# A change to a kernel

A Trainium2 kernel in raw Bass. Each change is traced through the code before it is run; then its result is given, and at the end why.

## The inputs

From the reference program:

~~~python
kernel_name = 'mk_adaln_d2_jaxref_r8_28c836'
~~~

The reference program's inputs, by name, type and shape:

~~~text
L0_attn_x: float32 [8, 256, 128]
L0_attn_w_qkv: float32 [384, 128]
L0_attn_w_gated: float32 [128, 128]
L0_attn_w_proj: float32 [128, 128]
L0_attn_gn_weight: float32 [128]
L0_attn_gn_bias: float32 [128]
L0_ffn_Wg: float32 [128, 8]
L0_ffn_W1: float32 [8, 128, 512]
L0_ffn_b1: float32 [8, 512]
L0_ffn_W2: float32 [8, 512, 128]
L0_ffn_b2: float32 [8, 128]
L0_c: float32 [8, 128]
L0_wmod: float32 [128, 768]
L1_attn_Wq: float32 [128, 128]
L1_attn_Wk: float32 [128, 128]
L1_attn_Wv: float32 [128, 128]
L1_attn_Wo: float32 [128, 128]
L1_ffn_router_w: float32 [8, 128]
L1_ffn_router_b: float32 [8]
L1_ffn_gate_w: float32 [8, 512, 128]
L1_ffn_up_w: float32 [8, 512, 128]
L1_ffn_down_w: float32 [8, 128, 512]
L1_c: float32 [8, 128]
L1_wmod: float32 [128, 768]
~~~

## The kernel

This version passes the check below. Parts that the changes do not touch are left out, as marked.

~~~python
from contextlib import ExitStack
import numpy as np
import concourse.bass as bass
from concourse import mybir
F32 = mybir.dt.float32
BF16 = mybir.dt.bfloat16
I32 = mybir.dt.int32
U32 = mybir.dt.uint32
ALU = mybir.AluOpType
ACT = mybir.ActivationFunctionType
AX_X = mybir.AxisListType.X
P = 128
NB, T, C = 8, 256, 128
H, HD = 16, 8
E, F = 8, 512
TOK = NB * T
NT = TOK // P
KT = T // P
FK = F // P
CHOICES = 2
TILES = (CHOICES * TOK + E * (P - 1)) // P
RING = 4
# ... lines 23 to 34 left out
CONST_COLS = [("ident", P), ("causal", P), ("same_head", P),
              ("head_avg", P), ("before", P), ("iota", P), ("expert_id", P), ("restart", P),
              ("quad", 4), ("den_rows", 8), ("stack_head", 1), ("steps128", 16), ("trash", TILES), ("tile_id", 32), ("pid1", 1)]
# ... lines 38 to 43 left out
def shape_constants():
# ... lines 45 to 67 left out
    put("den_rows", p[:, None] == 16 * np.arange(8)[None, :] + HD)
    put("stack_head", ((p - (P - 2 * H)) // 2)[:, None])
    put("before", p[:, None] < p[None, :])
    put("iota", p[None, :])
    put("expert_id", (p // NT)[None, :])
    put("restart", (p % NT != 0)[None, :])
    put("steps128", (P * np.arange(16))[None, :])
    put("trash", CHOICES * TOK + 1 + P * np.arange(TILES)[None, :] + p[:, None])
    put("tile_id", np.arange(2 * NT)[None, :])
    put("pid1", (p + 1)[:, None])
    return out.astype(np.float32), rotary.astype(np.float32)
def spread_rows(w):
# ... lines 80 to 85 stand in the diff
                     "mix3_", "mixed_x", "v_"), NB),
# ... lines 87 to 99 stand in the diff
def all_tiles(step):
    for n in range(TILES):
        step(n, n % RING, n // RING)
def split_layer(name):
    for at in (-1, -3):
        for base in (name[:at], name[:at - 1]):
            if base in LAYER0_TOTAL and name[at] in "01":
                return base, int(name[at]), name[at:][1:]
    return name, 0, ""
class Named(dict):
    def __init__(self, make):
        super().__init__()
# ... lines 112 to 115 left out
def at_least(eng, sem, count, base=0):
    if count > 0:
        eng.wait_ge(sem, count + base)
def cnt(b):
    return max(0, min(b + 1, NB))
def adaln_layers(nc, ins, out):
    ctx = ExitStack()
    with ctx:
        def sb(name, shape, dt=F32):
            return ctx.enter_context(nc.sbuf_tensor(name, [P] + shape, dt))
        def dram(name, shape, dt=F32):
            return nc.dram_tensor(name, shape, dt, kind="Internal").ap()
        handle = Named(lambda name: ctx.enter_context(nc.semaphore(name)))
        sem = Named(lambda name: handle["%s%s" % split_layer(name)[::2]])
        base = Named(lambda name: LAYER0_TOTAL[split_layer(name)[0]] * split_layer(name)[1]
                     if split_layer(name)[0] in LAYER0_TOTAL else 0)
# ... lines 132 to 143 left out
        tile_id_b = sb("tile_id_b", [CHOICES * NT], BF16)
# ... lines 145 to 154 left out
        b_now = sb("b_now", [RING, FK])
# ... lines 156 to 165 left out
        qk = sb("qk", [3, 2 * T])
# ... lines 167 to 195 left out
        weight = sb("weight", [CHOICES, NT])
        picked_b = sb("picked_b", [E, NT], BF16)
        tiles_before_b = sb("tiles_before_b", [E, NT], BF16)
        total_b = sb("total_b", [E], BF16)
# ... lines 200 to 203 left out
        slot = sb("slot", [CHOICES * NT])
        slot_i = sb("slot_i", [CHOICES * NT], I32)
        tile_i = sb("tile_i", [CHOICES * NT], I32)
        lane_i = sb("lane_i", [CHOICES * NT], I32)
        slot_tile = sb("slot_tile", [CHOICES * NT], BF16)
        slot_lane = sb("slot_lane", [CHOICES * NT], BF16)
        tile_exp_f = sb("tile_exp_f", [TILES])
        tile_exp = sb("tile_exp", [TILES], I32)
        ident_lo = sb("ident_lo", [TILES])
        ident_all = sb("ident_all", [TILES])
        empty = sb("empty", [TILES])
        empty_at = sb("empty_at", [TILES])
        wrap = sb("wrap", [TILES])
        src_f = sb("src_f", [TILES])
        src_row = sb("src_row", [TILES], U32)
        dst_row = sb("dst_row", [TILES], U32)
# ... lines 220 to 222 left out
        def guests(host, host_dt, layout):
# ... lines 224 to 230 left out
            for shape, dt in layout:
# ... lines 232 to 235 left out
                if len(shape) > 1:
                    names = [f"n{i}" for i in range(len(shape))]
                    v = v.rearrange(f"p ({' '.join(names)}) -> p {' '.join(names)}", **dict(zip(names, shape)))
# ... lines 239 to 248 left out
        y_mix, y_mix2, y_mix3, max_t, den_wide = guests(
            qk, F32, [([KT, C], F32)] * 3 + [([2, T], BF16), ([4, 8, 16], F32)])
# ... lines 251 to 256 left out
        w2_now, b2_now = guests(qk, F32, [([2, FK, C], F32), ([2, C], F32)])
        (y_pair,) = guests(rot, F32, [([2, CHOICES, KT, C], F32)])
        (last_pair,) = guests(stack_q[:, 0:2, :], BF16, [([CHOICES, NT, C], F32)])
        last_mix1, last_mix2, last_mix3 = guests(stack_k[:, 0:3, :], BF16, [([NT, C], F32)] * 3)
        (hot_vals,) = guests(parts, BF16, [([CHOICES * NT, 2, TILES], BF16)])
        (hot_lane,) = guests(rot, F32, [([4 * LANES, P], BF16)])
        hot_tile, ended = guests(rest, F32, [([CHOICES * NT, TILES], BF16), ([TILES, E], F32)])
        x_rows, y_rows, x_t, r_eq, r_idx, second, picked, upto = guests(
            probs, F32, [([RING, C], F32), ([RING, C], F32), ([2, P], F32)] + [([E, NT], F32)] * 5)
        B2, pick, place, place_c = guests(y_pad, F32, [([E, C], F32), ([CHOICES, E, NT], F32)] + [([E, NT], F32)] * 2)
        bank = [ctx.enter_context(nc.psum_tensor(f"bank{i}", [P, 512], F32)) for i in range(4)]
        pair = [ctx.enter_context(nc.psum_tensor(f"pair{i}", [P, 1024], F32)) for i in range(2)]
        P0, P1, P2, Y0 = bank
        HIDDEN = P1[:, :], P2[:, :]
        UP = Y0[:, :], pair[0][:, 0:512]
        Y_ROWS = pair[0][:, 512:512 + C], pair[1][:, 0:C]
# ... lines 273 to 279 stand in the diff
        block = ctx.enter_context(nc.Block())
        def exp_cells(g):
            s0, t0 = ((0, 0), (0, P), (P, P))[g % 3]
            return [(4 * (g // 3) + n, s0, t0, P) for n in range(4)]
        def is_diagonal(g):
            return g % 3 != 1
        def diagonals(b, g):
            return 8 * b + sum(is_diagonal(i) for i in range(g + 1))
        def half_bank(g):
            return pair[1][:, (g % 2) * 512:(g % 2 + 1) * 512]
        LAG = {0: dict(scores=1, back=2, route=3, last=4, logits=4), 1: dict(max_rows=2, mods=3, back=4, logits=5, last=5)}
        def stages(l, s):
            got = {"front": s, "next": s + 1} | {k: s - v for k, v in LAG[l].items()}
# ... lines 293 to 300 left out
        def _(sp):
# ... lines 302 to 318 left out
            def store_h(l, b):
                sp.wait_ge(sem[f"h_tok{l}"], base[f"h_tok{l}"] + 2 * (b + 1))
                sp.dma_start(h_d[l][b * T:(b + 1) * T, :].rearrange("(k p) c -> p k c", p=P), h_tok[:, b % 2])\
                  .then_inc(sem[f"h_stored{l}_{b % 2}"], 16)
            def store_parts(l, b):
                sp.wait_ge(sem[f"part3_{l}"], base[f"part3_{l}"] + b + 1)
                d = parts_d[l, b % 2]
                at_least(sp, sem[f"stacked{l}_{b % 2}"], 96 * (b // 2), base[f"stacked{l}_{b % 2}"])
                sp.dma_start(d.rearrange("a s d (h t) -> (d h) (a s) t", t=T),
                             parts[:, b % 2, :, :].rearrange("p a (s t) -> p (a s) t", s=2))\
                  .then_inc(sem[f"parts_out{l}_{b % 2}"], 16)
            def load_stacks(l, b):
                d = parts_d[l, b % 2]
                sp.wait_ge(sem[f"parts_out{l}_{b % 2}"], base[f"parts_out{l}_{b % 2}"] + 16 * (b // 2 + 1))
                if b == 0:
                    sp.wait_ge(sem["pv_0"], 4 * NB)
                    sp.wait_ge(sem["y_ps0"], TILES)
# ... lines 336 to 338 left out
                for k_part, n in ((0, 3), (1, 2), (2, 1)):
                    sp.dma_start(stack_q[row:row + n * HD, r, :], d[0:n, 0].rearrange("n d f -> d n f"))\
                      .then_inc(sem[f"stacked{l}_{b % 2}"], 16)
# ... lines 342 to 344 left out
                    sp.dma_start(stack_k[row:row + n * HD, r, :], k_src)\
                      .then_inc(sem[f"stacked{l}_{b % 2}"], 16)
                    row += n * HD
            def spread_heads():
                sp.wait_ge(sem["stack_heads"], 1)
                sp.wait_ge(sem["pv_0"], 4 * NB)
                sp.wait_ge(sem["y_ps0"], TILES)
                for r in range(STACKS):
                    sp.dma_start(stack_k[MAX_ROW:STACK_ROWS, r, :], stack_k[P - 2 * H:P, 0, :]).then_inc(sem["heads_spread"], 16)
            def stack_max(b):
                sp.wait_ge(sem["max_t"], b + 1)
                at_least(sp, sem["scores_exp"], SLOTS * cnt(b - STACKS))
# ... lines 357 to 371 stand in the diff
            def load_mod(l, b):
                at_least(sp, sem[f"h_tok{l}"], 2 * cnt(b - 4), base[f"h_tok{l}"])
                if b == 0:
                    sp.wait_ge(sem["mod_stored"], 16)
                    if l == 1:
                        sp.wait_ge(sem["h_tok0"], 2 * NB)
                sp.dma_start(mod_bc[:, b % 4, :].rearrange("p (k c) -> p k c", k=3),
                             mod_of(l, slice(2, 5), b).broadcast_to((P, 3, C))).then_inc(sem[f"mod_bc{b % 4}_{l}"], 16)
            def load_gb(l):
                if l == 1:
                    sp.wait_ge(sem["mix3_0"], NB)
                sp.dma_start(gb_bc[:, :, :], mod_of(l, 5, slice(0, NB)).broadcast_to((P, NB, C))).then_inc(sem[f"gb_bc{l}"], 16)
            sp.wait_ge(sem["mod_rows"], 1)
            sp.dma_start(mod_d, mod_rows[:, :]).then_inc(sem["mod_stored"], 16)
            for s in STEPS[0]:
                b = stages(0, s)
                if b["scores"] is not None:
                    load_mod(0, b["scores"])
                    if b["scores"] == 0:
                        load_gb(0)
                if b["route"] is not None:
                    store_h(0, b["route"])
            sp.wait_ge(sem["v_ps0"], NB)
            sp.dma_start(w_qk[:, :], ins["w_qk1"]).then_inc(sem["w1_in"], 16)
            sp.dma_start(w_v[:, :], ins["w_v1"]).then_inc(sem["w1_in"], 16)
# ... lines 397 to 409 stand in the diff
                    load_mod(1, b["mods"])
                if b["front"] is not None:
                    store_parts(1, b["front"])
                if b["max_rows"] is not None:
                    stack_max(b["max_rows"])
                if b["front"] is not None:
                    load_stacks(1, b["front"])
                if b["back"] is not None:
                    store_h(1, b["back"])
# ... lines 419 to 425 stand in the diff
                for a in range(CHOICES):
                    sp.dma_start(last_pair[:, a, h * n:(h + 1) * n, :], src[h, :, a]).then_inc(sem[f"last_in{h}"], 16)
            for b in range(NB):
                sp.wait_ge(sem["mixed_x1"], base["mixed_x1"] + b + 1)
                sp.dma_start(ov[:, b], X[:, b * KT:(b + 1) * KT, :]).then_inc(sem["stored"], 16)
            sp.wait_ge(sem["stored"], 16 * NB)
        @block.tensor
        def _(pe):
            def transpose_x(l, b):
                pe.wait_ge(sem[f"xh{l}_0"], base[f"xh{l}_0"] + 2 * (b + 1))
                if b == 0 and l == 0:
                    pe.wait_ge(sem["consts_in"], 16)
                for k in range(KT):
                    i = pe.transpose(P0[:, k * P:(k + 1) * P], xh[:, 0, b % 2, k], const("ident"))
# ... lines 440 to 488 left out
            def keys_to_tokens(b):
# ... lines 490 to 492 left out
                pe.transpose(P1[:, 0:P], qk[:, b % 3, T:T + P], const("ident")).then_inc(sem["k_tok_ps"], 1)
# ... lines 494 to 507 left out
            def average_heads(b):
# ... lines 509 to 511 left out
                pe.matmul(P2[:, 0:2], const("head_avg"), gn_mv[:, :], start=True, stop=True).then_inc(sem["gn_avg_ps"], 1)
# ... lines 513 to 524 left out
            def transpose_h2(l, b):
                pe.wait_ge(sem[f"h_tok{l}"], base[f"h_tok{l}"] + 2 * (b + 1))
                for k in range(KT):
                    i = pe.transpose(P0[:, k * P:(k + 1) * P], h_tok[:, b % 2, k], const("ident"))
# ... lines 529 to 544 left out
            for s in STEPS[0]:
# ... lines 546 to 560 left out
                if s == 0:
                    pe.wait_ge(sem["mod_t"], 8)
                    pe.transpose(P1[:, 0:P], mod_pad[:, :], const("ident")).then_inc(sem["mod_rows_ps"], 1)
# ... lines 564 to 598 left out
            def routing(l):
                pe.wait_ge(sem[f"picked_b{l}"], base[f"picked_b{l}"] + 1)
                pe.wait_ge(sem[f"tiles_before_b{l}"], base[f"tiles_before_b{l}"] + 1)
# ... lines 602 to 604 left out
                pe.matmul(P0[:, 0:P], before_b[:, :], flat(picked_b), start=True, stop=False)
                pe.matmul(P0[:, 0:P], ones_b[:, :], flat(tiles_before_b), start=False, stop=True)\
                  .then_inc(sem[f"ranks_ps{l}"], 1)
                pe.wait_ge(sem[f"total_b{l}"], base[f"total_b{l}"] + 1)
                pe.matmul(P1[:, 0:E], ones_b[:, :], total_b[:, :], start=True, stop=True).then_inc(sem[f"counts_ps{l}"], 1)
                pe.wait_ge(sem[f"hot_vals{l}"], base[f"hot_vals{l}"] + 2)
                for n in range(CHOICES * NT):
                    pe.wait_ge(sem[f"hot_lane{l}"], base[f"hot_lane{l}"] + n + 1)
                    pe.matmul(P2[:, 0:2 * TILES], hot_lane[:, n % (4 * LANES), :], hot_vals[:, n].rearrange("p a j -> p (a j)"),
                              start=(n == 0), stop=(n == CHOICES * NT - 1)).then_inc(sem[f"slot_ps{l}"], 1)
            def expert_tiles(l):
                def transpose_rows(n, r, uses):
                    pe.wait_ge(sem[f"gathered{r}_{l}"], base[f"gathered{r}_{l}"] + 16 * (uses + 1))
                    pe.transpose(P0[:, 0:P], x_rows[:, r, :], const("ident")).then_inc(sem[f"x_t_e_ps{l}"], 1)
                def first(n, r):
# ... lines 620 to 624 left out
                    for which, (banks, done) in enumerate(((HIDDEN, f"hidden_ps{l}"), (UP, "up_ps"))[:l + 1]):
# ... lines 626 to 629 left out
                        i.then_inc(sem[done], 1)
                def second(n, r):
                    at_least(pe, sem[f"y_rows{l}"], n - 1, base[f"y_rows{l}"])
# ... lines 633 to 640 left out
                def step(n, r, uses):
                    first(n, r)
                    if exists(n + 1):
                        transpose_rows(n + 1, (r + 1) % RING, uses + (r + 1) // RING)
                    if exists(n - 1):
                        second(n - 1, (r - 1) % RING)
                transpose_rows(0, 0, 0)
                all_tiles(step)
                second(TILES - 1, (TILES - 1) % RING)
# ... lines 650 to 702 left out
            def dens_by_token(b):
                pe.wait_ge(sem["softmax_y"], b + 1)
                for k in range(4):
                    i = pe.matmul(P1[:, 8 * k:8 * k + 8], y_keep[:, b % 2, k * P:(k + 1) * P], const("den_rows"),
                                  start=True, stop=True)
                i.then_inc(sem["den_ps"], 1)
            def spread_dens(b):
                pe.wait_ge(sem["den_wide"], b + 2)
                for k in range(4):
                    i = pe.matmul(P1[:, k * P:(k + 1) * P], den_wide[:, k].rearrange("p r x -> p (r x)"), const("ident"), start=True, stop=True)
# ... lines 713 to 759 left out
        def _(ve):
            def norm_stats(l, which, b):
                tag = f"{l}_{which}"
# ... lines 763 to 768 left out
                ve.tensor_scalar(var_eps[:, which, :], mv[:, which, :, 1], EPS, None, ALU.add).then_inc(sem[f"var{tag}"], 1)
            def norm_apply(l, which, b):
                tag = f"{l}_{which}"
# ... lines 772 to 776 left out
                for k in range(KT):
                    ve.tensor_scalar(xh[:, which, b % 2, k], X[:, b * KT + k, :], mv[:, which, k, 0:1], rstd[:, which, k:k + 1],
                                     ALU.subtract, ALU.mult).then_inc(sem[f"xh{tag}"], 1)
            def read_logits(l, b):
                ve.wait_ge(sem[f"logits_ps{l}"], base[f"logits_ps{l}"] + b + 1)
                dst = logits[:, :, b * KT:(b + 1) * KT].rearrange("p e k -> p k e")
                src = (P2, P1)[l][:, 0:KT * E].rearrange("p (k e) -> p k e", e=E)
                if l == 0:
                    ve.tensor_copy(dst, src).then_inc(sem[f"logits{l}"], 1)
                else:
                    ve.tensor_tensor(dst, src, router_b[:, :].unsqueeze(1).broadcast_to((P, KT, E)), ALU.add)\
                      .then_inc(sem[f"logits{l}"], 1)
            def add_to_x(l, b):
                ve.wait_ge(sem[f"out_ps{l}"], base[f"out_ps{l}"] + b + 1)
                xs = X[:, b * KT:(b + 1) * KT, :]
                ve.tensor_tensor(xs, P1[:, 0:T].rearrange("p (k c) -> p k c", k=KT), xs, ALU.add)\
                  .then_inc(sem[f"x_mid{l}"], 1)
            def mask_scores(b, g):
# ... lines 795 to 798 left out
                ve.tensor_tensor(probs[:, 2 * (g % 2):2 * (g % 2) + 2, :].rearrange("p a (n t) -> p (a n) t", t=P),
                                 pair[g % 2][:, :].rearrange("p (n t) -> p n t", t=P),
                                 const("causal").unsqueeze(1).broadcast_to((P, 8, P)), ALU.mult).then_inc(sem["masked"], 1)
            def group_stats(b):
# ... lines 803 to 808 left out
                ve.scalar_tensor_tensor(out=gn_mv[:, 1:2], in0=gn_mv[:, 0:1], scalar=gn_mv[:, 0:1], in1=gn_mv[:, 1:2],
                                        op0=ALU.mult, op1=ALU.add).then_inc(sem["gn_sq"], 1)
            def group_var(b):
                ve.wait_ge(sem["gn_avg"], b + 1)
                ve.scalar_tensor_tensor(out=gn_ve[:, 0:1], in0=gn_avg[:, 0:1], scalar=gn_avg[:, 0:1], in1=gn_avg[:, 1:2],
                                        op0=ALU.mult, op1=ALU.subtract).then_inc(sem["gn_neg"], 1)
                ve.wait_ge(sem["gn_neg"], b + 1)
                ve.tensor_scalar(gn_ve[:, 1:2], gn_ve[:, 0:1], -1.0, EPS, ALU.mult, ALU.add).then_inc(sem["gn_var"], 1)
            def group_apply(b):
# ... lines 818 to 820 left out
                ve.tensor_tensor(gn_ab[:, 0:1], gn_rstd[:, :], gn[:, 0:1], ALU.mult).then_inc(sem["gn_a"], 1)
                ve.wait_ge(sem["gn_a"], b + 1)
                ve.scalar_tensor_tensor(out=gn_ab[:, 1:2], in0=gn_avg[:, 0:1], scalar=gn_ab[:, 0:1], in1=gn[:, 1:2],
                                        op0=ALU.mult, op1=ALU.subtract).then_inc(sem["gn_b"], 1)
                ve.wait_ge(sem["gn_b"], b + 1)
                at_least(ve, sem["o_t0"], b)
                ve.tensor_scalar(y_n[:, :], y_t[:, b % 3, :], gn_ab[:, 0:1], gn_ab[:, 1:2], ALU.mult, ALU.subtract)\
                  .then_inc(sem["y_n"], 1)
            def rotate(b):
# ... lines 830 to 833 left out
                ve.tensor_tensor(rot[:, 0], P0[:, :], rotary[:, 0], ALU.mult).then_inc(sem["rot_a"], 1)
                ve.wait_ge(sem["qks_ps"], b + 1)
                ve.tensor_tensor(rot[:, 1], P1[:, :], rotary[:, 1], ALU.mult).then_inc(sem["rot_b"], 1)
            def mask_state(b):
# ... lines 838 to 840 left out
                ve.tensor_tensor(by_quad(state[:, :]), P0[:, 0:C].rearrange("p (j q e) -> p j q e", j=4, q=4),
                                 by_quad(const("same_head")), ALU.mult).then_inc(sem["state"], 1)
# ... lines 843 to 854 left out
            ve.tensor_scalar(ready[:, :, :, 1], raw[:, :, :, 1], 1.0, None, ALU.add).then_inc(sem["mod_t"], 1)
# ... lines 856 to 862 left out
            ve.tensor_tensor(pos, pos, up, ALU.mult).then_inc(sem["mod_t"], 1)
            ve.wait_ge(sem["mod_t"], 7)
            ve.tensor_tensor(ready[:, :, :, 2], pos, low, ALU.add).then_inc(sem["mod_t"], 1)
# ... lines 866 to 901 left out
            def routing(l):
                steps = routing_steps
                def done(i):
                    i.then_inc(sem["routing"], 1)
                    steps[0] += 1
                    ve.wait_ge(sem["routing"], steps[0])
# ... lines 908 to 913 left out
                ids = const("expert_id").rearrange("p (e i) -> p e i", e=E)
                for choice, (src, top) in enumerate(((L, r_max), (second[:, :, :], r_max2))):
                    if choice == 1:
                        done(ve.scalar_tensor_tensor(out=second[:, :, :], in0=pick[:, 0], scalar=-BIG, in1=L,
                                                     op0=ALU.mult, op1=ALU.add))
                    done(ve.tensor_reduce(top[:, :], by_tile(src), AX_X, ALU.max))
                    done(ve.tensor_tensor(r_eq[:, :, :], src, over_e(top[:, :]), ALU.is_equal))
                    done(ve.scalar_tensor_tensor(out=r_idx[:, :, :], in0=r_eq[:, :, :], scalar=-64.0, in1=ids,
                                                 op0=ALU.mult, op1=ALU.add))
                    done(ve.tensor_reduce(r_min[:, :], by_tile(r_idx[:, :, :]), AX_X, ALU.min))
                    done(ve.tensor_tensor(pick[:, choice], r_idx[:, :, :], over_e(r_min[:, :]), ALU.is_equal))
                ve.tensor_tensor(gap[:, :], r_max2[:, :], r_max[:, :], ALU.subtract).then_inc(sem[f"gap{l}"], 1)
                done(ve.tensor_tensor(picked[:, :, :], pick[:, 0], pick[:, 1], ALU.add))
                ve.tensor_copy(picked_b[:, :, :], picked[:, :, :]).then_inc(sem[f"picked_b{l}"], 1)
                flat = lambda t: t[:, :, :].rearrange("p e i -> p (e i)")
                done(ve.tensor_tensor_scan(flat(upto), const("restart"), flat(picked), 0.0, ALU.mult, ALU.add))
                ve.tensor_tensor(tiles_before_b[:, :, :], upto[:, :, :], picked[:, :, :], ALU.subtract)\
                  .then_inc(sem[f"tiles_before_b{l}"], 1)
                ve.tensor_copy(total_b[:, :], upto[:, :, NT - 1]).then_inc(sem[f"total_b{l}"], 1)
                ve.wait_ge(sem[f"counts_ps{l}"], base[f"counts_ps{l}"] + 1)
                done(ve.tensor_tensor(over[:, :, :], P1[:, 0:E].unsqueeze(2).broadcast_to((P, E, 16)),
                                      const("steps128").unsqueeze(1).broadcast_to((P, E, 16)), ALU.is_gt))
                done(ve.tensor_reduce(n_tiles[:, :], over[:, :, :], AX_X, ALU.add))
                done(ve.tensor_tensor_scan(tile_end[:, :], ones[:, 0:E], n_tiles[:, :], 0.0, ALU.mult, ALU.add))
                done(ve.tensor_tensor(tile_start[:, :], tile_end[:, :], n_tiles[:, :], ALU.subtract))
                ve.wait_ge(sem[f"ranks_ps{l}"], base[f"ranks_ps{l}"] + 1)
                done(ve.scalar_tensor_tensor(out=place[:, :, :], in0=tile_start[:, :].unsqueeze(2).broadcast_to((P, E, NT)),
                                             scalar=float(P), in1=P0[:, 0:P].rearrange("p (e i) -> p e i", e=E),
                                             op0=ALU.mult, op1=ALU.add))
                for choice in range(CHOICES):
                    done(ve.tensor_tensor(place_c[:, :, :], pick[:, choice], place[:, :, :], ALU.mult))
                    done(ve.tensor_reduce(slot[:, choice * NT:(choice + 1) * NT], by_tile(place_c[:, :, :]), AX_X, ALU.add))
                done(ve.tensor_copy(slot_i[:, :], slot[:, :]))
                ve.tensor_scalar(tile_i[:, :], slot_i[:, :], 7, None, ALU.logical_shift_right).then_inc(sem[f"gap{l}"], 1)
                done(ve.tensor_scalar(lane_i[:, :], slot_i[:, :], P - 1, None, ALU.bitwise_and))
                ve.wait_ge(sem[f"gap{l}"], base[f"gap{l}"] + 2)
                ve.tensor_copy(slot_tile[:, :], tile_i[:, :]).then_inc(sem[f"gap{l}"], 1)
                done(ve.tensor_copy(slot_lane[:, :], lane_i[:, :]))
                ve.wait_ge(sem[f"gap{l}"], base[f"gap{l}"] + 3)
                i = (ve.tensor_tensor(hot_tile[:, :, :], slot_tile[:, :].unsqueeze(2).broadcast_to((P, CHOICES * NT, TILES)),
                                      iota_b[:, 0:TILES].unsqueeze(1).broadcast_to((P, CHOICES * NT, TILES)),
# ... lines 955 to 957 left out
                ve.tensor_scalar(hot_vals[:, :, 0, :], hot_tile[:, :, :], const("pid1"), None, ALU.mult)\
                  .then_inc(sem[f"hot_vals{l}"], 1)
                for n in range(0, CHOICES * NT, LANES):
                    at_least(ve, sem[f"slot_ps{l}"], n - 3 * LANES, base[f"slot_ps{l}"])
                    ve.tensor_tensor(hot_lane[:, n % (4 * LANES):n % (4 * LANES) + LANES, :],
                                     iota_b[:, :].unsqueeze(1).broadcast_to((P, LANES, P)),
                                     slot_lane[:, n:n + LANES].unsqueeze(2).broadcast_to((P, LANES, P)), ALU.is_equal)\
                      .then_inc(sem[f"hot_lane{l}"], LANES)
                done(ve.tensor_tensor(ended[:, :, :], tile_end[:, :].unsqueeze(1).broadcast_to((P, TILES, E)),
                                      const("iota")[:, 0:TILES].unsqueeze(2).broadcast_to((P, TILES, E)), ALU.is_le))
                done(ve.tensor_reduce(tile_exp_f[:, :], ended[:, :, :], AX_X, ALU.add))
                ve.tensor_scalar(tile_exp[:, :], tile_exp_f[:, :], float(E - 1), None, ALU.min).then_inc(sem[f"tile_exp{l}"], 1)
                ve.wait_ge(sem[f"slot_ps{l}"], base[f"slot_ps{l}"] + CHOICES * NT)
                done(ve.tensor_copy(ident_lo[:, :], P2[:, 0:TILES]))
                done(ve.scalar_tensor_tensor(out=ident_all[:, :], in0=P2[:, TILES:2 * TILES], scalar=float(P), in1=ident_lo[:, :],
                                             op0=ALU.mult, op1=ALU.add))
                done(ve.tensor_scalar(wrap[:, :], ident_all[:, :], TOK + 0.5, -float(TOK), ALU.is_gt, ALU.mult))
# ... lines 975 to 984 stand in the diff
                ve.tensor_tensor(weight[:, 1, :], gap_exp[:, :], weight[:, 0, :], ALU.mult).then_inc(sem[f"weights{l}"], 1)
            def expert_tiles(l):
                def copy_second(n, r):
                    e = ve.value_load(tile_exp[0:1, bass.ds(n, 1)], min_val=0, max_val=E - 1)
                    ve.tensor_copy(w2_now[:, r % 2], W2[:, bass.ds(e, 1), :, :].rearrange("p e k c -> p (e k) c"))\
                      .then_inc(sem[f"w2_now{l}"], 1)
                    if l == 0:
                        ve.tensor_copy(b2_now[:, r % 2, :], B2[:, bass.ds(e, 1), :]).then_inc(sem["w2_now0"], 1)
# ... lines 993 to 999 stand in the diff
                    else:
                        ve.tensor_copy(y_rows[:, r, :], Y_ROWS[r % 2]).then_inc(sem["y_rows1"], 1)
                def step(n, r, uses):
                    at_least(ve, sem[f"y_ps{l}"], n - 1, base[f"y_ps{l}"])
                    if l == 0:
                        ve.wait_ge(sem["w_now0"], 2 * n + 2)
                        ve.wait_ge(sem["hidden_ps0"], n + 1)
                        for k in range(FK // 2):
                            i = ve.tensor_scalar(hid_t[:, r % 2, k * P:(k + 1) * P], HIDDEN[r % 2][:, k * P:(k + 1) * P],
                                                 b_now[:, r, k:k + 1], 0.0, ALU.add, ALU.max)
                        i.then_inc(sem["hid_t0"], 1)
                    else:
                        ve.wait_ge(sem["act_hid1"], base["act_hid1"] + n + 1)
                        ve.wait_ge(sem["up_ps"], n + 1)
                        ve.tensor_tensor(hid_t[:, r % 2, :], UP[r % 2], hid_g[:, r % 2, :], ALU.mult).then_inc(sem["hid_t1"], 1)
                    if exists(n - 1):
                        keep_rows(n - 1, (r - 1) % RING, uses - (r == 0))
                    if l == 0:
                        at_least(ve, sem["y_rows0"], n)
                    if exists(n + 1):
                        copy_second(n + 1, r + 1)
                ve.wait_ge(sem[f"tile_exp{l}"], base[f"tile_exp{l}"] + 1)
# ... lines 1022 to 1024 left out
                keep_rows(TILES - 1, (TILES - 1) % RING, (TILES - 1) // RING)
            def mix(l, b):
                for k in range(KT):
                    ve.wait_ge(sem[f"mix1_{l}"], base[f"mix1_{l}"] + 2 * b + k + 1)
                    at_least(ve, sem[f"mix3_{l}"], b, base[f"mix3_{l}"])
                    ve.scalar_tensor_tensor(out=y_mix2[:, k, :], in0=y_pair[:, b % 2, 1, k],
                                            scalar=weight[:, 1, b * KT + k:b * KT + k + 1], in1=y_mix[:, k, :],
                                            op0=ALU.mult, op1=ALU.add).then_inc(sem[f"mixed{l}"], 1)
            def mix_into_x(l, b):
                ve.wait_ge(sem[f"mix3_{l}"], base[f"mix3_{l}"] + b + 1)
                xs = X[:, b * KT:(b + 1) * KT, :]
                ve.tensor_tensor(xs, xs, y_mix3[:, :, :], ALU.add).then_inc(sem[f"mixed_x{l}"], 1)
# ... lines 1037 to 1049 left out
            def split_max(b):
# ... lines 1051 to 1053 left out
                ve.tensor_scalar(hi, row_max[:, :, :], -1.0, None, ALU.mult).then_inc(sem["max_hi"], 1)
                ve.wait_ge(sem["max_hi"], b + 1)
                ve.scalar_tensor_tensor(out=lo, in0=row_max[:, :, :], scalar=-1.0, in1=hi, op0=ALU.mult, op1=ALU.subtract)\
# ... lines 1057 to 1063 left out
                at_least(ve, sem["den_wide"], b + 1)
                ve.reciprocal(den_inv[:, :, :].rearrange("p k r -> p (k r)"), P1[:, 0:32]).then_inc(sem["den_inv"], 1)
            def divide(b):
                ve.wait_ge(sem["spread_ps"], b + 1)
                at_least(ve, sem["out_ps1"], b, base["out_ps1"])
                ve.tensor_tensor(o_wide[:, :, :].rearrange("p a t -> p (a t)"), y_keep[:, b % 2, :], P1[:, :], ALU.mult)\
# ... lines 1070 to 1112 left out
            for b in range(NB + 2):
                if b < NB:
                    for k in range(KT):
                        i = b * KT + k
                        ve.wait_ge(sem["mix1_1"], base["mix1_1"] + i + 1)
                        ve.scalar_tensor_tensor(out=last_mix2[:, i, :], in0=last_pair[:, 1, i, :], scalar=weight[:, 1, i:i + 1],
                                                in1=last_mix1[:, i, :], op0=ALU.mult, op1=ALU.add).then_inc(sem["mixed1"], 1)
                if b >= 2:
                    xs = slice((b - 2) * KT, (b - 1) * KT)
                    ve.wait_ge(sem["mix3_1"], base["mix3_1"] + b - 1)
                    ve.tensor_tensor(X[:, xs, :], X[:, xs, :], last_mix3[:, xs, :], ALU.add).then_inc(sem["mixed_x1"], 1)
        @block.scalar
        def _(act):
# ... lines 1126 to 1132 left out
            def split_heads(b):
                act.wait_ge(sem["qk0"], b + 1)
                at_least(act, sem["scores0"], 4 * cnt(b - 2))
                for j in range(4):
                    i = act.activation(q_heads[b % 2][:, j, :], qk[:, b % 3, 0:T], ACT.Copy, scale=const("quad")[:, j:j + 1])
                i.then_inc(sem["q_heads"], 1)
            def first_part(l, b):
                at_least(act, sem[f"parts_out{l}_{b % 2}"], 16 * (b // 2), base[f"parts_out{l}_{b % 2}"])
# ... lines 1141 to 1199 left out
            def expert_tiles(l):
# ... lines 1201 to 1203 left out
                def copy_first(n, r, e):
                    if l == 0:
                        act.copy(b_now[:, r, :], B1[:, bass.ds(e, 1), :].rearrange("p e k -> p (e k)")).then_inc(sem["w_now0"], 1)
                        act.copy(w_now[:, r % 2, 0, :], W1[:, bass.ds(e, 1), :].rearrange("p e f -> p (e f)"))\
                           .then_inc(sem["w_now0"], 1)
                    else:
                        act.copy(w_now[:, r % 2, 0, :], W1[:, bass.ds(e, 1), :].rearrange("p e f -> p (e f)"))\
                           .then_inc(sem["w_now1"], 1)
                        act.copy(w_now[:, r % 2, 1, :], W_up[:, bass.ds(e, 1), :].rearrange("p e f -> p (e f)"))\
                           .then_inc(sem["w_now1"], 1)
                def expert_of(n):
                    return act.value_load(tile_exp[0:1, bass.ds(n, 1)], min_val=0, max_val=E - 1)
                def step(n, r, uses):
# ... lines 1217 to 1231 left out
                    if exists(n + 2):
                        copy_first(n + 2, (r + 2) % RING, e)
                act.wait_ge(sem[f"tile_exp{l}"], base[f"tile_exp{l}"] + 1)
                act.wait_ge(sem[f"experts{l}_in"], 16 * (2 * E + 2 * (l == 0)))
                if l == 1:
                    act.wait_ge(sem["up_in"], 16 * E)
                for n in range(2):
                    copy_first(n, n, expert_of(n))
                    if n == 0:
                        keep_x_t(0, 0)
                all_tiles(step)
            def gap_exp_of(l):
# ... lines 1244 to 1250 stand in the diff
                    act.activation(y_mix[:, k, :], y_pair[:, b % 2, 0, k], ACT.Copy, scale=weight[:, 0, b * KT + k:b * KT + k + 1])\
                       .then_inc(sem[f"mix1_{l}"], 1)
            act.wait_ge(sem["scores0"], 4 * NB)
            b2 = ins["b2"].rearrange("(a e) c -> a (e c)", a=1)
            act.dma_start(B2[:, :, :].rearrange("p e c -> p (e c)"), b2.broadcast_to((P, E * C))).then_inc(sem["experts0_in"], 16)
            gap_exp_of(0)
            expert_tiles(0)
            act.wait_ge(sem["y_ps0"], TILES)
            act.wait_ge(sem["w_now0"], 2 * TILES)
            act.wait_ge(sem["w2_now0"], 2 * TILES)
            for s in STEPS[1]:
                b = stages(1, s)
# ... lines 1263 to 1297 left out
                            act.wait_ge(sem["den_wide"], 1)
                        act.copy(den_wide[:, :, :, 0:HD].rearrange("p k r x -> p (k r) x"),
                                 den_inv[:, :, :].rearrange("p k r -> p (k r)").unsqueeze(2).broadcast_to((P, 32, HD)))\
                           .then_inc(sem["den_wide"], 1)
# ... lines 1302 to 1322 left out
        def _(gp):
            def inverse_root(l, which, b):
                gp.wait_ge(sem[f"var{l}_{which}"], base[f"var{l}_{which}"] + b + 1)
                gp.tensor_tensor(rstd[:, which, :], var_eps[:, which, :], half_neg[:, :], ALU.pow)\
                  .then_inc(sem[f"rstd{l}_{which}"], 1)
            def modulate_rows(l, b):
                gp.wait_ge(sem[f"xh{l}_1"], base[f"xh{l}_1"] + 2 * (b + 1))
                gp.wait_ge(sem[f"mod_bc{b % 4}_{l}"], base[f"mod_bc{b % 4}_{l}"] + 16 * (b // 4 + 1))
                wide = lambda k: mod_bc[:, b % 4, k * C:(k + 1) * C].unsqueeze(1).broadcast_to((P, KT, C))
                at_least(gp, sem[f"h_stored{l}_{b % 2}"], 16 * (b // 2), base[f"h_stored{l}_{b % 2}"])
                at_least(gp, sem[f"h2_ps{l}"], cnt(b - 2), base[f"h2_ps{l}"])
                gp.tensor_tensor(h_tmp[:, :, :], xh[:, 1, b % 2], wide(2), ALU.mult).then_inc(sem[f"h_mul{l}"], 1)
                gp.wait_ge(sem[f"h_mul{l}"], base[f"h_mul{l}"] + b + 1)
                gp.tensor_tensor(h_tok[:, b % 2], h_tmp[:, :, :], wide(1), ALU.add).then_inc(sem[f"h_tok{l}"], 2)
            def scale_w_out(l, b):
# ... lines 1338 to 1341 left out
                gp.wait_ge(sem[f"mod_bc{b % 4}_{l}"], base[f"mod_bc{b % 4}_{l}"] + 16 * (b // 4 + 1))
                if l == 0:
                    at_least(gp, sem["out_ps0"], cnt(b - 2))
                    gp.tensor_tensor(w_out[:, b % 2, :], w_proj[:, :], mod_bc[:, b % 4, 0:C], ALU.mult).then_inc(sem["w_out0"], 1)
                else:
                    at_least(gp, sem["out_ps1"], b, base["out_ps1"])
                    gp.tensor_tensor(w_out_wide[:, :, :], w_proj_wide[:, :, :],
                                     mod_bc[:, b % 4, 0:C].unsqueeze(1).broadcast_to((P, 2, C)), ALU.mult).then_inc(sem["w_out1"], 1)
# ... lines 1350 to 1359 left out
            for dst, name in ((before_b, "before"), (iota_b, "iota"), (ident_b, "ident"), (tile_id_b, "tile_id")):
                gp.tensor_copy(dst[:, :], const(name)).then_inc(sem["bf16_consts"], 1)
# ... lines 1362 to 1365 left out
            gp.tensor_scalar(stack_k[:, 0, :].rearrange("p (h t) -> p h t", h=H),
                             const("iota")[:, 0:H].unsqueeze(2).broadcast_to((P, H, T)), const("stack_head"), None, ALU.is_equal).then_inc(sem["stack_heads"], 1)
            for s in STEPS[0]:
# ... lines 1369 to 1374 left out
                if a is not None:
# ... lines 1376 to 1378 left out
                    gp.tensor_tensor(qk[:, a % 3, :], rot[:, 0], rot[:, 1], ALU.add).then_inc(sem["qk0"], 1)
                if z is not None:
# ... lines 1381 to 1383 left out
                    gp.tensor_tensor(o_t[:, z % 2, :], y_n[:, :], sgate[:, z % 6, :], ALU.mult).then_inc(sem["o_t0"], 1)
# ... lines 1385 to 1390 left out
            def expert_tiles(l):
                def gather(n):
                    at_least(gp, sem[f"x_t_e_ps{l}"], n - RING + 1, base[f"x_t_e_ps{l}"])
                    gp.indirect_dma_start(out=x_rows[:, n % RING, :], out_offset=None, in_=h_d[l],
                                          in_offset=bass.IndirectOffsetOnAxis(ap=src_row[:, n:n + 1], axis=0))\
                      .then_inc(sem[f"gathered{n % RING}_{l}"], 16)
                def scatter(n):
                    gp.wait_ge(sem[f"y_rows{l}"], base[f"y_rows{l}"] + n + 1)
                    gp.indirect_dma_start(out=ye_d[l], out_offset=bass.IndirectOffsetOnAxis(ap=dst_row[:, n:n + 1], axis=0),
                                          in_=y_rows[:, n % RING, :], in_offset=None)\
                      .then_inc(sem[f"scattered{n % RING}_{l}"], 16)
                gp.wait_ge(sem[f"gap{l}"], base[f"gap{l}"] + 4)
                gp.tensor_tensor(hot_vals[:, :, 1, :], hot_tile[:, :, :],
                                 tile_id_b[:, :].unsqueeze(2).broadcast_to((P, CHOICES * NT, TILES)), ALU.mult)\
                  .then_inc(sem[f"hot_vals{l}"], 1)
                gp.wait_ge(sem[f"src_row{l}"], base[f"src_row{l}"] + 1)
                for r in range(2):
# ... lines 1408 to 1418 stand in the diff
                gp.wait_ge(sem[f"mixed{l}"], base[f"mixed{l}"] + 2 * (b + 1))
                at_least(gp, sem[f"mixed_x{l}"], b, base[f"mixed_x{l}"])
                gp.tensor_tensor(y_mix3[:, :, :], y_mix2[:, :, :], gb_bc[:, b, :].unsqueeze(1).broadcast_to((P, KT, C)),
                                 ALU.mult).then_inc(sem[f"mix3_{l}"], 1)
            expert_tiles(0)
            for r in range(4):
                gp.memset(v_packed[r][:, :, :], 1.0).then_inc(sem["v_ones"], 1)
            gp.memset(den_wide[:, :, :, :], 1.0).then_inc(sem["den_wide"], 1)
            gp.wait_ge(sem["v_ones"], 4)
            for r in range(4):
                gp.memset(v_packed[r].rearrange("p k (q x) -> p (k q) x", q=8)[:, :, 16:32], 0.0).then_inc(sem["v_ones"], 1)
            for s in STEPS[1]:
# ... lines 1431 to 1440 stand in the diff
                        cells = probs[:, i % 4, :].rearrange("p (n t) -> p n t", t=P)
                        gp.affine_select(out=cells, in_=cells, compare_op=ALU.is_ge, fill=0.0, base=0,
                                         pattern=[[0, 4], [1, P]], channel_multiplier=-1)\
                          .then_inc(sem["probs_causal"], 1)
                    if g == 1 and n is not None and n > 0:
                        inverse_root(1, 0, n)
                    if g == 2 and z is not None:
                        scale_w_out(1, z)
                    if g == 5 and a is not None:
                        third_part(1, a)
                    if g == 7 and 0 <= s and s + 2 < NB:
                        mix3(0, s + 2)
# ... lines 1453 to 1458 left out
            for b in range(NB):
                rows = slice(b * KT, (b + 1) * KT)
                gp.wait_ge(sem["mixed1"], base["mixed1"] + 2 * (b + 1))
                gp.tensor_tensor(last_mix3[:, rows, :], last_mix2[:, rows, :],
                                 gb_bc[:, b, :].unsqueeze(1).broadcast_to((P, KT, C)), ALU.mult).then_inc(sem["mix3_1"], 1)
# ... lines 1464 to 1501 left out
~~~

## The check

Each version is built for the chip and then run in the instruction-level simulator with its race detector on. The run must end, and the outputs must be finite and agree with the reference within bounds. A version can fail by a data race, a semaphore race, a deadlock, NaN or inf, wrong values, a read of memory that it has not written, or a refusal by the build. The simulator fills memory that was never written with NaN and refuses most reads of bytes that still belong to an earlier tile.

## Change 1, to the kernel above

~~~diff
--- before.py
+++ after.py
@@ -80,6 +80,8 @@
     out = np.zeros((2, 4, 2, 16, C), w.dtype)
     out[:, :, :, 0:HD] = w.reshape(2, 2, 4, HD, C).transpose(0, 2, 1, 3, 4)
     return out.reshape(2 * P, C)
+def uses_of(r):
+    return (TILES - r + RING - 1) // RING
 LAYER0_TOTAL = {
     **dict.fromkeys(("x_t_ps", "h_t", "v_ps", "x_mid", "out_ps", "w_out", "o_t", "h_mul",
                      "h2_ps", "h2_t", "logits_ps", "logits", "qk_ps", "var", "rstd",
@@ -87,13 +89,13 @@
     **dict.fromkeys(("stats", "mv", "xh", "h_tok", "mix1_", "mixed"), 2 * NB),
     **dict.fromkeys(("x_t", "x_t_e_ps", "hidden_ps", "act_hid", "hid_t", "y_ps", "y_rows"), TILES),
     "w_now": 2 * TILES, "w2_now": 2 * TILES,
-    **{f"{way}{r}": 16 * ((TILES - r + RING - 1) // RING) for way in ("gathered", "scattered") for r in range(RING)},
-    **dict.fromkeys(("ranks_ps", "counts_ps", "total_b", "picked_b", "tiles_before_b", "src_row", "dst_row", "tile_exp",
+    **{f"gathered{r}": 16 * uses_of(r) for r in range(RING)},
+    **dict.fromkeys(("ranks_ps", "counts_ps", "total_b", "picked_b", "tiles_before_b", "src_row", "tile_exp",
                      "gap_exp", "weights"), 1),
     "gap": 4,
     "pv_": 4 * NB, "slot_ps": CHOICES * NT, "hot_lane": CHOICES * NT, "hot_vals": 2, "gb_bc": 16,
     **{f"mod_bc{r}": 16 * NB // 4 for r in range(4)},
-    "h_stored": 16 * NB // 2, "pair_in": 32 * NB // 2,
+    "h_stored": 16 * NB // 2, "pair_in": 64 * NB // 2,
 }
 def exists(n):
     return 0 <= n < TILES
@@ -273,7 +275,7 @@
         parts_d = dram("parts_d", [2, 2, PARTS, 2, HD, H * T], BF16)
         mod_d = dram("mod_d", [P, C])
         h_d = [dram(f"h_d{l}", [TOK, C]) for l in range(2)]
-        ye_d = [dram(f"ye_d{l}", [CHOICES * TOK + TILES * P, C]) for l in range(2)]
+        ye_d = [dram("ye_d0", [TILES * P, C]), dram("ye_d1", [CHOICES * TOK + TILES * P, C])]
         def const(name):
             a, b = CONST_AT[name]
             return consts[:, a:b]
@@ -357,15 +359,10 @@
                 sp.dma_start(stack_q[MAX_ROW:STACK_ROWS, b % STACKS, :].rearrange("p (h t) -> p h t", h=H),
                              max_t[0:2 * H, b % 2, :].unsqueeze(1).broadcast_to((2 * H, H, T)))\
                   .then_inc(sem[f"max_in{b % 2}"], 16)
-            def load_pair(l, b):
-                if b == 0:
-                    for r in range(RING):
-                        sp.wait_ge(sem[f"scattered{r}_{l}"],
-                                   base[f"scattered{r}_{l}"] + LAYER0_TOTAL[f"scattered{r}"])
-                at_least(sp, sem[f"mixed{l}"], 2 * cnt(b - 2), base[f"mixed{l}"])
-                src = ye_d[l][0:CHOICES * TOK, :].rearrange("(a b k p) c -> b p a k c", a=CHOICES, k=KT, p=P)[b]
-                for a in range(CHOICES):
-                    sp.dma_start(y_pair[:, b % 2, a], src[:, a]).then_inc(sem[f"pair_in{l}_{b % 2}"], 16)
+            def store_tiles():
+                for n in range(TILES):
+                    sp.wait_ge(sem["y_rows0"], n + 1)
+                    sp.dma_start(ye_d[0][n * P:(n + 1) * P, :], y_rows[:, n % RING, :]).then_inc(sem[f"tile_out{n % RING}"], 16)
             def mod_of(l, kinds, b):
                 rows = mod_d[0:2 * 6 * NB, :].rearrange("(l k b) c -> l k b c", l=2, k=6)
                 return rows[l:l + 1, kinds, b, :]
@@ -397,13 +394,9 @@
             sp.wait_ge(sem["w_out0"], NB)
             sp.wait_ge(sem["o_t0"], NB)
             sp.dma_start(w_proj_wide[:, :, :], ins["w_proj1"].rearrange("(a p) c -> p a c", a=2)).then_inc(sem["w1_in"], 16)
+            store_tiles()
             for s in STEPS[1]:
                 b = stages(1, s)
-                if s == -1:
-                    load_pair(0, 0)
-                    load_pair(0, 1)
-                elif s + 2 < NB:
-                    load_pair(0, s + 2)
                 if s == -1:
                     spread_heads()
                 if b["mods"] is not None:
@@ -419,7 +412,7 @@
             load_gb(1)
             ov = out.rearrange("b (k p) c -> p b k c", p=P)
             for r in range(RING):
-                sp.wait_ge(sem[f"scattered{r}_1"], base[f"scattered{r}_1"] + LAYER0_TOTAL[f"scattered{r}"])
+                sp.wait_ge(sem[f"scattered{r}_1"], 16 * uses_of(r))
             n = NT // LAST_LOADS
             src = ye_d[1][0:CHOICES * TOK, :].rearrange("(a h i p) c -> h p a i c", a=CHOICES, h=LAST_LOADS, p=P)
             for h in range(LAST_LOADS):
@@ -975,10 +968,11 @@
                 done(ve.scalar_tensor_tensor(out=src_f[:, :], in0=wrap[:, :], scalar=-1.0, in1=ident_all[:, :],
                                              op0=ALU.add, op1=ALU.add))
                 ve.tensor_scalar(src_row[:, :], src_f[:, :], 0.0, None, ALU.max).then_inc(sem[f"src_row{l}"], 1)
-                done(ve.tensor_scalar(empty[:, :], ident_all[:, :], 0.5, None, ALU.is_lt))
-                done(ve.tensor_tensor(empty_at[:, :], empty[:, :], const("trash"), ALU.mult))
-                ve.scalar_tensor_tensor(out=dst_row[:, :], in0=empty_at[:, :], scalar=-1.0, in1=ident_all[:, :],
-                                        op0=ALU.add, op1=ALU.add).then_inc(sem[f"dst_row{l}"], 1)
+                if l == 1:
+                    done(ve.tensor_scalar(empty[:, :], ident_all[:, :], 0.5, None, ALU.is_lt))
+                    done(ve.tensor_tensor(empty_at[:, :], empty[:, :], const("trash"), ALU.mult))
+                    ve.scalar_tensor_tensor(out=dst_row[:, :], in0=empty_at[:, :], scalar=-1.0, in1=ident_all[:, :],
+                                            op0=ALU.add, op1=ALU.add).then_inc(sem[f"dst_row{l}"], 1)
                 ve.wait_ge(sem[f"gap_exp{l}"], base[f"gap_exp{l}"] + 1)
                 done(ve.tensor_scalar(gap_den[:, :], gap_exp[:, :], 1.0, None, ALU.add))
                 done(ve.reciprocal(weight[:, 0, :], gap_den[:, :]))
@@ -993,7 +987,7 @@
                 def keep_rows(n, r, uses):
                     if l == 0:
                         ve.wait_ge(sem["w2_now0"], 2 * n + 2)
-                    at_least(ve, sem[f"scattered{r}_{l}"], 16 * uses, base[f"scattered{r}_{l}"])
+                    at_least(ve, sem[(f"tile_out{r}", f"scattered{r}_1")[l]], 16 * uses)
                     ve.wait_ge(sem[f"y_ps{l}"], base[f"y_ps{l}"] + n + 1)
                     if l == 0:
                         ve.tensor_tensor(y_rows[:, r, :], Y_ROWS[r % 2], b2_now[:, r % 2, :], ALU.add).then_inc(sem["y_rows0"], 1)
@@ -1244,7 +1238,7 @@
                 act.wait_ge(sem[f"gap{l}"], base[f"gap{l}"] + 1)
                 act.activation(gap_exp[:, :], gap[:, :], ACT.Exp).then_inc(sem[f"gap_exp{l}"], 1)
             def mix1(l, b):
-                act.wait_ge(sem[f"pair_in{l}_{b % 2}"], base[f"pair_in{l}_{b % 2}"] + 32 * (b // 2 + 1))
+                act.wait_ge(sem[f"pair_in{l}_{b % 2}"], base[f"pair_in{l}_{b % 2}"] + 64 * (b // 2 + 1))
                 act.wait_ge(sem[f"weights{l}"], base[f"weights{l}"] + 1)
                 for k in range(KT):
                     at_least(act, sem[f"mixed{l}"], 2 * (b - 1) + k + 1, base[f"mixed{l}"])
@@ -1408,11 +1402,25 @@
                     gp.wait_ge(sem[f"h_stored{l}_{r}"], base[f"h_stored{l}_{r}"] + 16 * (NB // 2))
                 for n in range(RING):
                     gather(n)
-                gp.wait_ge(sem[f"dst_row{l}"], base[f"dst_row{l}"] + 1)
+                if l == 1:
+                    gp.wait_ge(sem["dst_row1"], base["dst_row1"] + 1)
                 for n in range(TILES):
                     if n + RING < TILES:
                         gather(n + RING)
-                    scatter(n)
+                    if l == 1:
+                        scatter(n)
+                if l == 0:
+                    gp.wait_ge(sem["y_rows0"], TILES)
+            def gather_pair(b, i):
+                a, k = i // KT, i % KT
+                if b == 0 and i == 0:
+                    for r in range(RING):
+                        gp.wait_ge(sem[f"tile_out{r}"], 16 * uses_of(r))
+                at_least(gp, sem["mixed0"], 2 * cnt(b - 2))
+                gp.indirect_dma_start(out=y_pair[:, b % 2, a, k], out_offset=None, in_=ye_d[0],
+                                      in_offset=bass.IndirectOffsetOnAxis(
+                                          ap=slot_i[:, a * NT + b * KT + k:a * NT + b * KT + k + 1], axis=0))\
+                  .then_inc(sem[f"pair_in0_{b % 2}"], 16)
             def mix3(l, b):
                 if b == 0:
                     gp.wait_ge(sem[f"gb_bc{l}"], base[f"gb_bc{l}"] + 16)
@@ -1431,10 +1439,15 @@
                 b = stages(1, s)
                 a, z, n = b["front"], b["back"], b["next"]
                 if s == -1:
+                    for c in range(2):
+                        for i in range(CHOICES * KT):
+                            gather_pair(c, i)
                     mix3(0, 0)
                     inverse_root(1, 0, 0)
                     mix3(0, 1)
                 for g in range(SLOTS):
+                    if g < CHOICES * KT and 0 <= s and s + 2 < NB:
+                        gather_pair(s + 2, g)
                     w, i = group_at(s, g, EXP_LEAD)
                     if w is not None and is_diagonal(i):
                         gp.wait_ge(sem["exped"], SLOTS * w + i + 1)
~~~

### Trace

1. Hunks in order.
 - `uses_of(r)` is new. `LAYER0_TOTAL` loses `scattered{r}` and `dst_row`; `pair_in` becomes 64 * 4.
 - `ye_d[0]` shrinks to `[TILES * P, C]`.
 - `load_pair` is removed. `store_tiles` on SP writes whole tiles of `y_rows` into `ye_d[0]` and increments `tile_out{r}`. It is called before `STEPS[1]`.
 - SP's last wait becomes `16 * uses_of(r)`.
 - `dst_row` is computed for l = 1 only.
 - `keep_rows` waits on `tile_out{r}` (l = 0) or `scattered{r}_1` (l = 1).
 - `mix1` waits for multiples of 64.
 - GpSimd scatters in l = 1 only, waits `y_rows0 >= TILES` in l = 0, and gets `gather_pair`, indexed by `slot_i`, called at s == -1 and in slots g < 4.

2. Constants. TILES = (4096 + 8 * 127) // 128 = 5112 // 128 = 39, KT = 2, NT = 16. `uses_of` gives (39+3)//4 = 10, 41//4 = 10, 40//4 = 10 and 39//4 = 9. Tiles 0..38 place 0,4..36 on r = 0 (10), 1..37 (10), 2..38 (10) and 3..35 (9). The counts agree.

3. Do the names resolve? `split_layer("tile_out0")` tries "tile_out" and "tile_ou", neither a key, and at -3 the character is "u"; the whole name stays, with base 0. "scattered0_1": at -1 the bases "scattered0_" and "scattered0" are no longer keys; at -3 the character is "0" and "scattered" is no key. So it is its own semaphore from 0, which matches the waits without base. "dst_row1" has base 0 and one increment, wait 1. "pair_in0_1" splits at -3 into "pair_in", 0, "_1". Layer 1 of the final mix uses `last_pair`, so the new total is not consumed by a printed line. Four more semaphores come into being; the total cannot be formed from the print.

4. Is the ring of `y_rows` safe? Tile 0: `keep_rows(0, 0, 0)` needs no wait, increments `y_rows0` to 1, SP passes `n + 1` = 1 and stores slot 0. Tile 4: `keep_rows(4, 0, 1)` waits `tile_out0 >= 16`, which only the tile 0 store can supply, since the tile 4 store waits `y_rows0 >= 5`. Tile 38: r = 2, uses 9, wait 144, after nine stores. One store per semaphore is in flight, so the Trainium skill's warning about two DMAs sharing a semaphore does not bite.

5. Can SP reach `store_tiles`? Before it stand `v_ps0`, `w_out0` and `o_t0` waits, all for attention of layer 0, and the `store_h` calls. The gathers' `h_stored` needs those `store_h` calls, and they precede. The removed `load_pair(0, 0)` blocked SP at nearly the same point, for the end of the same phase. No cycle with `keep_rows`.

6. Are the slots correct gather rows? `place` is `tile_start * 128 + rank`, with `before` strict (`p < p'`) and `tiles_before_b` exclusive, so ranks start at 0. `slot` is therefore zero-based. Tile n, lane p of the expert output is row n * 128 + p, which `store_tiles` writes at `ye_d[0][n * P:(n + 1) * P]`. The largest slot is below 39 * 128 = 4992, the row count. Column `a * NT + b * KT + k` on partition p belongs to token b*256 + k*128 + p; the old load put the same token at `y_pair[p, b % 2, a, k]`. i = 0..3 gives (0,0), (0,1), (1,0), (1,1). Equal.

7. Are all rows written and finite? `src_row` clamps with `max` 0, so empty slots gather row 0, and `tile_exp` is clamped to E - 1; all 39 tiles are computed and stored. No gather hits unwritten DRAM.

8. Is `slot_i` ready and still alive? VectorE writes it under `done`, which waits. It later increments `y_rows0`; SP waits for that, and its stores raise `tile_out`; `gather_pair(0, 0)` waits `16 * uses_of(r)` on all four. The first gather thus follows every store, and later ones follow in GpSimd's program order. It is overwritten by `routing(1)`, which follows logits of all batches of layer 1, which need `mixed_x0`, which needs `mix1_0`, which needs `pair_in`. Completed gathers, then. The index dtype is I32 where the earlier gathers take U32; nothing printed rules on it, and the Trainium skill does not say. The output is `[P, C]` and the index `[P, 1]`, the form of `gather`.

9. Reuse of `y_pair`. Gathers of batch b wait `mixed0 >= 2 * cnt(b - 2)`: b = 2 waits 2, b = 7 waits 12. VectorE's `mixed0` for batch b - 2 follows its own read and ScalarE's `mix1_` read. So both halves are free. `pair_in0_0` reaches 64 for b = 0; b = 2's increments start only after ScalarE passed 64, then 128, 192, 256. The four gathers may finish in any order, and only the full sum is awaited.

10. Aliases. `y_pair` lies on `rot`, with `hot_lane`. PE's reads of `hot_lane` end at `slot_ps`, awaited by VectorE before `src_row`, awaited by GpSimd. `y_rows` lies on `probs`: do SP's reads end before layer 1 exponentials write there? The exponentials need scores from X after mix(0, 0), which needs `pair_in`, which needs all `tile_out`. Closed by the waits at `b == 0 and i == 0`.

11. What went with `load_pair`? SP no longer waits for the scatters or `mixed0`. Its later writes carry their own waits: `spread_heads` and `load_stacks` have `pv_0` and `y_ps0 >= TILES`, `load_mod` has `h_tok0`, `load_gb` has `mix3_0`. The removed scatters also held GpSimd's `den_wide` and `v_packed` memsets behind `y_rows0`; `gp.wait_ge(sem["y_rows0"], TILES)` restores that, and `y_rows0 = 39` follows the last reads of `w2_now` and `b2_now`, which share `qk` with `den_wide`.

12. Can GpSimd block in `STEPS[1]`? At s = 0 `gather_pair(2, g)` waits `mixed0 >= 2`, already waited for by `mix3(0, 0)`. At s = 5 it is batch 7, wait 12, satisfied by `mix3(0, 5)` at s = 3. So the gathers do not stall on it. ScalarE's `mix1(0, s + 2)` must not stand before an exponential that GpSimd awaits at g <= 2 by `exped`, since the fourth gather issues at g = 3. The slot of `mix1` and `EXP_LEAD` are left out; `mix3(0, s + 2)` stands at g == 7, later than g = 3. No cycle is visible.

13. Layer 1: `keep_rows` waits 16 * uses on a semaphore counting from 0; `dst_row` is computed before `scatter`. SP's final wait is 160, 160, 160, 144. Complete.

14. Weighing: no printed line gives a fault. The riskiest access is the indirect read of `ye_d[0]` into `y_pair`, closed by the `tile_out` waits before the first gather. What remains open includes the unseen slot of `mix1` and any unseen wait on a removed semaphore. The version should pass.

Verdict before the run: it passes the check (chance of passing: 83 in 100).

### Result

The version passed the check. It also gave the right result on a Trainium2 chip.

## Why change 1 passed

A near version failed with a data race:

~~~text
RaceCondition: Single-core race (core 0)
WRITE(qk) without proper synchronization with prior op WRITE(qk) which is DVE instruction #477, but this WRITE is only synchronized with DVE instructions through #469.
Prior Instruction I-6309 : DVE TensorCopy out=[dt.float32@qk_set+1152:[[1536, 128], [1, 128]]] in=[dt.float32@y_pad_set:R[DVE_tmp_6314][[2048, 128], [1, 128]]]  update:S[w2_now]++1
Current Instruction I-11430 :  PL Memset out=[dt.float32@qk_set+1024:[[1536, 128], [1, 512]]] mode=Const constant=1065353216  update:S[den_wide]++1
~~~

From that version to this one (the hunks that bear on the fault; 5 others are left out):

~~~diff
--- before.py
+++ after.py
@@ -1408,9 +1410,11 @@
                     if l == 1:
                         scatter(n)
+                if l == 0:
+                    gp.wait_ge(sem["y_rows0"], TILES)
             def gather_pair(b, i):
                 a, k = i // KT, i % KT
                 if b == 0 and i == 0:
                     for r in range(RING):
-                        gp.wait_ge(sem[f"scattered{r}_0"], LAYER0_TOTAL[f"scattered{r}"])
+                        gp.wait_ge(sem[f"tile_out{r}"], 16 * uses_of(r))
                 at_least(gp, sem["mixed0"], 2 * cnt(b - 2))
                 gp.indirect_dma_start(out=y_pair[:, b % 2, a, k], out_offset=None, in_=ye_d[0],
~~~

The weakest place was an ordering that the change took away without naming it. `den_wide` and `b2_now` are both guests of `qk`. `w2_now` takes 2 * 4 * 128 = 1024 elements, so `b2_now` lies at 1024 to 1279. The three mixes (768) and `max_t` (256) put `den_wide` at 1024 to 1535.

Before the change, GpSimd ran `scatter(n)` in layer 0, and each one waited on `y_rows0`, up to 39. The later memset of `den_wide` was thereby held back. With layer 0's stores on SP, those waits left GpSimd.

The near version had nothing in their place. Its message shows this: the Memset I-11430 at `qk_set+1024`, 512 elements, overlaps the DVE TensorCopy I-6309 at `qk_set+1152`, the second half of `b2_now`. GpSimd was ordered only through DVE #469, while that copy is #477.

This version adds `gp.wait_ge(sem["y_rows0"], TILES)`. VectorE's last `keep_rows` waits `w2_now0` for 2 * 38 + 2 = 78, all copies, and `y_ps0` for 39, then reads `b2_now` and raises `y_rows0` to 39. So every write and read of those bytes precedes the memset.

The rule comes from the message and the code: two engines writing the same SBUF bytes need a semaphore chain. The Trainium skill's overview page likewise says that engines run in parallel and meet only through semaphores.

The trace in hindsight. The forecast was right. Step 11 decided it: it lists the waits lost with the scatters, names the `den_wide` memset, the shared `qk` bytes and the added `y_rows0` wait, which is exactly where the near version failed. No step that the verdict rests on is false, but steps 1 and 13 call the `scattered{r}_1` waits SP's last or final wait: in the print SP waits after them on `mixed_x1` and at the end on `stored`. Step 14 ranked the indirect read of `ye_d[0]` as the riskiest access, while the near version's message lies at the memset of step 11. Step 12 rested on the left-out slot of `mix1` and on `EXP_LEAD`; the pass settles that no deadlock arises there. It also settles the I32 index that step 8 left open, on the chip too, since the result there was right.

To carry over. When an engine's DMA issue moves to another queue, list the semaphore waits that go with it and check whether that engine's later writes to aliased bytes relied on them.
